# A change to a kernel

A Trainium2 kernel in raw Bass for eight cores. Each change is traced through the code before it is run; then its result is given, and at the end why.

## The inputs

The reference program's inputs, by name, type and shape, before any split over the cores:

~~~text
L0_attn_hidden_states: float32 [8, 2048, 2048]
L0_attn_Wq: float32 [2048, 2048]
L0_attn_Wk: float32 [2048, 2048]
L0_attn_Wv: float32 [2048, 2048]
L0_attn_Wo: float32 [2048, 2048]
L0_ffn_gate_w: float32 [32, 2048]
L0_ffn_Rg: float32 [128, 2048]
L0_ffn_Ru: float32 [128, 2048]
L0_ffn_Rd: float32 [128, 1408]
L0_ffn_Ug: float32 [32, 128, 128]
L0_ffn_Cg: float32 [32, 1408, 128]
L0_ffn_Uu: float32 [32, 128, 128]
L0_ffn_Cu: float32 [32, 1408, 128]
L0_ffn_Ud: float32 [32, 128, 128]
L0_ffn_Cd: float32 [32, 2048, 128]
L0_ffn_s_Rg: float32 [128, 2048]
L0_ffn_s_Ug: float32 [128, 128]
L0_ffn_s_Cg: float32 [2816, 128]
L0_ffn_s_Ru: float32 [128, 2048]
L0_ffn_s_Uu: float32 [128, 128]
L0_ffn_s_Cu: float32 [2816, 128]
L0_ffn_s_Rd: float32 [128, 2816]
L0_ffn_s_Ud: float32 [128, 128]
L0_ffn_s_Cd: float32 [2048, 128]
~~~

## The kernel

This version passes the check below. Parts that the changes do not touch are left out, as marked.

~~~python
import numpy as np
from contextlib import ExitStack
import concourse.bass as bass
import concourse.mybir as mybir
from concourse.bass_utils import run_bass_kernel_spmd
F32 = mybir.dt.float32
BF16 = mybir.dt.bfloat16
U32 = mybir.dt.uint32
AF = mybir.ActivationFunctionType
ALU = mybir.AluOpType
AX = mybir.AxisListType
B, S, H = 8, 2048, 2048
NH, HD = 32, 64
NHC = 16
E, I, R = 32, 1408, 128
NIC = 11
SI, NSC = 2816, 22
QT, NQT = 512, 4
EXPCAP = float(2 ** 30)
NT = 16
MT = 256
NM = 63
NLANE, PERLANE = 4, 16
XW = 260
XW2 = XW // 2
NOWHERE = 1 << 20
def _prep_inputs(ins):
    T = lambda a: np.ascontiguousarray(np.asarray(a).T.astype(np.float32, copy=False))
    d = {}
    d["WqT"] = T(ins["L0_attn_Wq"]); d["WkT"] = T(ins["L0_attn_Wk"])
    d["WvT"] = T(ins["L0_attn_Wv"]); d["WoT"] = T(ins["L0_attn_Wo"])
    d["rowT"] = np.ascontiguousarray(np.concatenate(
        [T(ins["L0_ffn_Rg"]), T(ins["L0_ffn_Ru"]), T(ins["L0_ffn_gate_w"])], axis=1))
    d["RdT"] = T(ins["L0_ffn_Rd"])
    tp = lambda a: np.transpose(np.asarray(a).astype(np.float32, copy=False), (0, 2, 1))
    d["U3T"] = np.ascontiguousarray(np.concatenate(
        [tp(ins["L0_ffn_Ug"]), tp(ins["L0_ffn_Uu"]), tp(ins["L0_ffn_Ud"])], axis=2)).reshape(E * R, 3 * R)
    d["CguT"] = np.ascontiguousarray(np.concatenate(
        [tp(ins["L0_ffn_Cg"]), tp(ins["L0_ffn_Cu"])], axis=2)).reshape(E * R, 2 * I)
    d["CdT"] = np.ascontiguousarray(tp(ins["L0_ffn_Cd"])).reshape(E * R, H)
    d["sRgT"] = T(ins["L0_ffn_s_Rg"]); d["sRuT"] = T(ins["L0_ffn_s_Ru"])
    d["sU3T"] = np.ascontiguousarray(np.concatenate(
        [T(ins["L0_ffn_s_Ug"]), T(ins["L0_ffn_s_Uu"]), T(ins["L0_ffn_s_Ud"])], axis=1))
    d["sCgT"] = T(ins["L0_ffn_s_Cg"]); d["sCuT"] = T(ins["L0_ffn_s_Cu"])
    d["sRdT"] = T(ins["L0_ffn_s_Rd"]); d["sCdT"] = T(ins["L0_ffn_s_Cd"])
    tri = np.tril(np.ones((128, 128), np.float32))
    d["c_trineg"] = -tri
    d["c_compneg"] = tri - 1.0
    d["c_before"] = np.triu(np.ones((128, 128), np.float32), 1)
    d["c_ones"] = np.ones((128, 128), np.float32)
    d["c_ident"] = np.eye(128, dtype=np.float32)
    key = 2 * np.arange(128)[:, None, None] + np.arange(2)[None, :, None]
    d["c_cap"] = np.where(key < np.arange(256)[None, None, :], EXPCAP, 0.0).astype(np.float32).reshape(128, 512)
    rows = lambda a: np.ascontiguousarray(np.broadcast_to(np.asarray(a, np.float32).reshape(1, -1), (128, np.size(a))))
    e = np.arange(E)
    d["c_iota"] = rows(e)
    d["c_tile"] = rows(np.arange(64))
    d["c_thr"] = rows(MT * np.arange(8))
    d["c_upto"] = rows((e[None, :] <= e[:, None]).astype(np.float32))
    p = np.arange(128)
    m = np.arange(NT)
    d["c_dst"] = np.ascontiguousarray((np.arange(4)[None, None, :] * S + m[None, :, None] * 128
                                       + p[:, None, None]).astype(np.float32).reshape(128, 64))
    col = np.zeros((128, 3), np.float32)
    col[:, 0] = p
    col[1:, 1] = E * R
    col[:, 2] = 4 * S + p
    d["c_col"] = col
    return d
DRAM_SHAPES = {
# ... lines 71 to 76 left out
    "c_ident": [128, 128], "c_cap": [128, 512], "c_iota": [128, E], "c_tile": [128, 64], "c_thr": [128, 8],
    "c_upto": [128, E * E], "c_dst": [128, 64], "c_col": [128, 3],
}
NCHUNK = 8
def attention_plan():
    groups = [(hp, qt, g, 256 if g == 2 * qt + 1 else 0)
              for hp in range(NHC) for qt in range(NQT) for g in range(2 * qt + 1, -1, -1)]
    per = len(groups) // NHC
    slots, done = {}, {}
    for hp in range(1, NHC):
        for n in range(4 * NCHUNK):
            c, part = divmod(n, 4)
            s = n * 55 // 32
            slots[(hp - 1) * per + s // 3, s % 3] = (hp, c, part)
            if part == 3:
                done[(hp - 1) * per + s // 3, s % 3] = hp * NCHUNK + c
    return groups, slots, done
GAP = 8
def feed_forward_plan():
# ... lines 96 to 99 left out
            t += GAP
        start[u] = t
        t += NSC if u[0] == "S" else 6
    end = t + 20
    at = {}
    def put(t, place, item):
        at.setdefault(t, {}).setdefault(place, []).append(item)
    for u in units:
# ... lines 108 to 130 left out
    first = start["M", 2]
    for n in range(64 * 16 // 4):
        put(first + n * 4 // 3, 4, ("V", n // 4, n % 4))
    order, ring = [("low", 0, 0, 0, p) for p in range(4)] + [("ranks",)], 0
    order += [("low", 1, 0, 1, p) for p in range(4)] + [("ring", 0, "zg", ("S", 0), 0), ("ring", 1, "zu", ("S", 0), 0)]
    ring = 2
    for t in range(end):
# ... lines 138 to 144 left out
def by_vector(kind, unit, i):
    if kind in ("x", "zd"):
        return True
    return kind == "y" and (i % 2 == 1 if unit[0] == "S" else i in (2, 6))
def build_program():
    nc = bass.Bass("TRN2", target_bir_lowering=False)
    dx = nc.dram_tensor("x", [S, H], F32, kind="ExternalInput").ap()
    dout = nc.dram_tensor("out", [S, H], F32, kind="ExternalOutput").ap()
    dr = {k: nc.dram_tensor(k, shp, F32, kind="ExternalInput").ap() for k, shp in DRAM_SHAPES.items()}
    d_xs = nc.dram_tensor("scr_slots", [64 * MT, XW2], U32, kind="Internal").ap()
    d_y = nc.dram_tensor("scr_y", [4 * S + 128, H], F32, kind="Internal").ap()
    d_v = nc.dram_tensor("scr_v", [S, H], BF16, kind="Internal").ap()
    pz = nc.alloc_psum_tensor("pz", [128, 2048], F32)
    pL = nc.alloc_psum_tensor("pL", [128, 1024], F32)
    po = nc.alloc_psum_tensor("po", [128, 512], F32)
    pq = nc.alloc_psum_tensor("pq", [128, 512], F32)
    bank = [pz.ap()[:, 512 * i:512 * i + 512] for i in range(4)]
# ... lines 162 to 165 left out
    G_BANK, U_BANK, RING, V_BANK, D_BANK = (0, 1), (2, 3), (4, 5), 6, 7
    O_BANK, Q_BANK = 6, 7
    def sb(name, shape, dtype, scope=None):
        if scope is None:
            return nc.alloc_sbuf_tensor(name, shape, dtype)
        return scope.enter_context(nc.sbuf_tensor(name, shape, dtype))
    t_tri = sb("tri", [128, 128], BF16)
    t_comp = sb("comp", [128, 128], BF16)
    t_idb = sb("idb", [128, 128], BF16)
    t_cap = sb("cap", [128, 512], BF16)
    s_wo123 = ExitStack()
    t_wo = [None] + [sb(f"wo{i}", [128, NHC * QT], BF16, s_wo123) for i in range(1, 4)]
    s_wo123.close()
    s_x = ExitStack()
    t_xnF = sb("xnF", [128, NHC * S], BF16, s_x)
    s_ff = ExitStack()
    t_before = sb("before", [128, 128], BF16, s_ff)
# ... lines 183 to 186 left out
    t_dst = sb("dst", [128, 64], F32, s_ff)
# ... lines 188 to 192 left out
    t_w4 = sb("w4", [128, 64], F32, s_ff)
    t_pos = sb("pos", [128, 64], U32, s_ff)
    t_widx = sb("widx", [128, 64], U32, s_ff)
    t_rows = sb("rows", [128, NT * 2 * XW2], U32, s_ff)
    t_xt = [sb(f"xt{i}", [128, 2 * XW2], U32, s_ff) for i in range(6)]
    t_zin = sb("zin", [128, 512], BF16, s_ff)
    t_zz = [sb(f"zz{i}", [128, 1024], BF16, s_ff) for i in range(2)]
# ... lines 200 to 203 left out
    s_zr = ExitStack()
    t_zrow = [sb(f"zrow{i}", [128, 4 * XW2], U32, s_zr) for i in range(2)]
    s_zr.close()
    t_yst = [sb(f"yst{i}", [128, H], F32, s_ff) for i in range(2)]
    t_vst = [sb(f"vst{i}", [128, 512], BF16, s_ff) for i in range(3)]
    s_wv = ExitStack()
    t_wv = [sb(f"wv{i}", [128, NHC * 512], BF16, s_wv) for i in range(2)]
# ... lines 211 to 223 left out
    t_rw = sb("rw", [128, NHC * 288], BF16, s_p)
# ... lines 225 to 238 left out
    t_same = sb("same", [128, 64], F32, s_d)
# ... lines 240 to 251 left out
    s_ff.close()
    s_at = ExitStack()
    t_oF = sb("oF", [128, NHC * S], BF16, s_at)
    t_wo[0] = sb("wo0", [128, NHC * QT], BF16, s_at)
    s_a2 = ExitStack()
    t_w = [sb(n, [128, NHC * 128], BF16, s_a2) for n in ("wq", "wk")]
    t_q = [sb(f"q{i}", [128, S], BF16, s_a2) for i in range(2)]
    t_k = [sb(f"k{i}", [128, S], BF16, s_a2) for i in range(2)]
    t_vtok = [sb(f"vtok{i}", [128, NHC * 128], BF16, s_a2) for i in range(2)]
    t_e = [sb(f"e{i}", [128, 4 * QT], BF16, s_a2) for i in range(3)]
    t_sp = [sb(f"sp{i}", [128, 2 * QT], BF16, s_a2) for i in range(3)]
    t_y = [sb(f"y{i}", [128, 2 * QT], BF16, s_a2) for i in range(2)]
    s_a2.close()
    t_ost = [sb(f"ost{i}", [128, H], F32, s_at) for i in range(3)]
    s_at.close()
    s_x.close()
    sem = nc.alloc_semaphore
    s_const = sem("const_loaded")
    s_rw = sem("row_weights_loaded")
    s_xl = [sem(f"x_loaded{i}") for i in range(3)]
    s_shw = sem("shared_weights_loaded")
    s_init = sem("slots_initialised")
    s_scat = [sem(f"rows_scattered{i}") for i in range(2)]
# ... lines 275 to 277 left out
    s_wcd = [sem(f"cd_loaded{i}") for i in range(NLANE)]
    s_wv = [sem(f"wv_loaded{i}") for i in range(2)]
    s_yst = [sem(f"y_stored{i}") for i in range(2)]
    s_ysc = [sem(f"y_scattered{i}") for i in range(2)]
    s_vst = [sem(f"v_stored{i}") for i in range(3)]
    s_w = [sem(f"w{n}_loaded") for n in "qk"]
    s_vt = [sem(f"vtok_loaded{i}") for i in range(2)]
# ... lines 285 to 287 left out
    s_zero = sem("zero_rows_ready")
# ... lines 289 to 322 left out
    s_vf = sem("v_filled")
    s_ve = sem("v_copied")
    s_pf = sem("chunk_filled")
    s_pe_ = sem("chunk_copied")
# ... lines 327 to 336 left out
    s_of = sem("proj_filled")
    s_oev = sem("proj_copied_by_vector")
    s_oea = sem("proj_copied_by_scalar")
    NCONST = 12 * 16
    NSHARED = 8 * 16
    groups, slots, done = attention_plan()
    K = len(groups)
    PER = K // NHC
    start, order = feed_forward_plan()
    UNITS = [("S", tt) for tt in range(4)] + [("M", i) for i in range(NM)]
    NSTEP = {u: NSC if u[0] == "S" else 6 for u in UNITS}
# ... lines 348 to 354 left out
    for item in order:
# ... lines 356 to 361 left out
    def evicted(n):
        who, before = ring[n]
        return (s_ringv, s_ringa)[who], before + 1
    def gu_read(n):
        o = max(i for i, u in enumerate(UNITS) if step0[u] <= n)
        if n == step0[UNITS[o]] + NSTEP[UNITS[o]] - 1:
            return s_dn, o + 1
        return s_gud, n + 1 - o
    def ordinal(u):
        return UNITS.index(u)
    def lane(i):
        return i % NLANE, i // NLANE
    def width(u, s):
        return 512 if u[0] == "S" or s < 5 else 256
    def ring_fill(pe, n):
        if n >= 2:
            pe.wait_ge(*evicted(n - 2))
    def sp_read(k):
        if groups[k][2] == 0:
            return s_tri, k + 1
        return s_spu, k + 1 - sum(g[2] == 0 for g in groups[:k])
    def feed_forward_done(eng):
        eng.wait_ge(s_ve, 64)
        eng.wait_ge(s_rds, len(UNITS))
        for n in (max(ring) - 1, max(ring)):
            eng.wait_ge(*evicted(n))
        for i in range(2):
            eng.wait_ge(s_yst[i], 16 * 8)
            eng.wait_ge(s_ysc[i], 16 * NM)
        for i in range(3):
            eng.wait_ge(s_vst[i], 16 * len(range(i, 64, 3)))
    def tensor_program(pe):
        pe.wait_ge(s_const, NCONST)
        for m in range(NT + 1):
            if m < NT:
                xn = t_xn[m % 2]
# ... lines 398 to 405 left out
            if m:
# ... lines 407 to 409 left out
                if r == 0:
                    pe.wait_ge(s_rw, 16)
                if r >= 2:
                    pe.wait_ge(s_rowv, r - 1)
# ... lines 414 to 416 left out
                                   t_rw[:, hc * 288:(hc + 1) * 288],
                                   start=(hc == 0), stop=True, skip_group_check=(hc != 0))
                mm.then_inc(s_row, 1)
        pe.wait_ge(s_shw, NSHARED)
        for item in order:
            if item[0] == "low":
                _, n, tt, i, part = item
# ... lines 424 to 444 left out
            elif item[0] == "gate":
# ... lines 446 to 464 left out
                W = zg.shape[1]
# ... lines 466 to 478 left out
            elif item[0] == "down":
# ... lines 480 to 482 left out
                W = 512 if u[0] == "S" else 256
# ... lines 484 to 492 left out
            elif item[0] == "ring":
# ... lines 494 to 515 left out
                elif kind == "zd":
                    pe.wait_ge(s_rds, o + 1)
                    ud = t_su3 if u[0] == "S" else t_u3[lane(u[1])[0]]
                    W = 512 if u[0] == "S" else 256
# ... lines 520 to 531 left out
            elif item[0] == "V":
                _, n, part = item
                ft, m = divmod(n, 16)
                if part == 0:
# ... lines 536 to 538 left out
                    if n:
                        pe.wait_ge(s_ve, n)
                for hc in range(4 * part, 4 * part + 4):
                    mm = pe.matmul(bank[V_BANK], t_xnF[:, hc * S + m * 128: hc * S + m * 128 + 128],
                                   t_wv[ft % 2][:, hc * 512:(hc + 1) * 512],
                                   start=(hc == 0), stop=True, skip_group_check=(hc != 0))
                if part == 3:
                    mm.then_inc(s_vf, 1)
        def piece(hp, c, part):
            n = hp * NCHUNK + c
            i, nt = divmod(c, 4)
            if part == 0:
                if n:
                    pe.wait_ge(s_pe_, n)
                if nt == 0:
                    pe.wait_ge(s_w[i], 16 * (hp + 1))
            for hc in range(4 * part, 4 * part + 4):
                mm = pe.matmul(bank[Q_BANK], t_w[i][:, hc * 128:(hc + 1) * 128],
                               t_xnF[:, hc * S + nt * QT: hc * S + (nt + 1) * QT],
                               start=(hc == 0), stop=True, skip_group_check=(hc != 0))
            if part == 3:
                mm.then_inc(s_pf, 1)
        def z(k):
            hp, qt, g, c0 = groups[k]
            par = hp % 2
            if qt == 0 and g == 1:
                pe.wait_ge(s_pe_, NCHUNK * (hp + 1))
            if k:
                pe.wait_ge(s_e, k)
            for ab in range(2):
                for hs in range(2):
                    p0 = 64 * hs
                    mm = pe.matmul(bank[2 * hs + ab][:, c0:QT],
                                   t_k[par][p0:p0 + 64, g * 256 + ab * 128:g * 256 + ab * 128 + 128],
                                   t_q[par][p0:p0 + 64, qt * QT + c0:(qt + 1) * QT], start=True, stop=True)
            mm.then_inc(s_z, 1)
        def suffix(k):
            hp, qt, g, c0 = groups[k]
            pe.wait_ge(s_n, k + 1)
            if c0 and k:
                pe.wait_ge(s_y2, k)
            sp = t_sp[k % 3]
            for hs in range(2):
                mm = pe.matmul(bank_L[hs][:, c0:QT], t_tri[:], sp[:, 512 * hs + c0:512 * hs + QT],
                               start=c0 > 0, stop=True, skip_group_check=c0 == 0)
            mm.then_inc(s_tri, 1)
        def carry(k):
            hp, qt, g, c0 = groups[k]
            pe.wait_ge(s_y2, k + 1)
            sp = t_sp[k % 3]
            for hs in range(2):
                mm = pe.matmul(bank_L[hs][:, c0:QT], t_comp[:], sp[:, 512 * hs + c0:512 * hs + QT],
                               start=False, stop=True, skip_group_check=True)
            mm.then_inc(s_spu, 1)
# ... lines 593 to 606 left out
                                   start=fresh, stop=True, skip_group_check=not fresh)
            mm.then_inc(s_o, 1)
        feed_forward_done(pe)
        for c in range(NCHUNK):
            for part in range(4):
                piece(0, c, part)
        z(0)
        for k in range(K + 3):
            if (k, 0) in slots:
# ... lines 616 to 641 left out
                               start=(hc == 0), stop=True, skip_group_check=(hc != 0))
            mm.then_inc(s_of, 1)
    def scalar_program(act):
        act.wait_ge(s_const, NCONST)
        for m in range(NT + 2):
            if m < NT:
                st = t_st[m % 2]
                act.wait_ge(s_var, m + 1)
                act.activation(st[:, 3:4], st[:, 2:3], AF.Ln).then_inc(s_lnv, 1)
                act.wait_ge(s_lnv, m + 1)
                act.activation(st[:, 4:5], st[:, 3:4], AF.Exp, scale=-0.5).then_inc(s_rstd, 1)
                act.wait_ge(s_nb, m + 1)
                if m >= 2:
# ... lines 655 to 661 left out
            if m >= 2:
                r = m - 2
                act.wait_ge(s_rowv, r + 1)
                act.activation(t_rows[:].bitcast(BF16).rearrange("p (m k w) -> p m k w", m=NT, k=2)[:, r, :, 0:256],
                               bank[2 + r % 2][:, 0:256].unsqueeze(1).to_broadcast([128, 2, 256]),
                               AF.Copy).then_inc(s_rowa, 1)
        act.wait_ge(s_dl, 1)
        act.activation(t_ex[:], t_dl[:], AF.Exp).then_inc(s_ex, 1)
        for item in order:
            if item[0] == "low" and item[4] == 3:
                _, n, tt, i, part = item
                act.wait_ge(s_low, n + 1)
                if tt:
                    act.wait_ge(s_ring, ring_at[("zg", "zu")[i], ("S", tt - 1), 0] + 1)
                act.activation(t_low[i][:], bank[V_BANK], AF.Copy).then_inc(s_lowe, 1)
            elif item[0] == "gate":
                _, t, u, s = item
                n = step0[u] + s
                W = width(u, s)
# ... lines 681 to 684 left out
            elif item[0] == "ring" and not by_vector(*item[2:]):
# ... lines 686 to 689 left out
                if kind in ("zg", "zu", "z"):
                    dst = t_zz[o % 2][:, 0:512] if kind in ("zg", "z") else t_zz[o % 2][:, 512:1024]
                    if o >= 2:
                        act.wait_ge(s_up, step0[UNITS[o - 1]])
                    act.activation(dst, bank[b], AF.Copy).then_inc(s_ringa, 1)
                else:
                    copy_y(act, u, i, b, s_ringa)
        def evict(n):
            hp, c = divmod(n, NCHUNK)
            act.wait_ge(s_pf, n + 1)
            if c < 4:
                act.activation(t_q[hp % 2][:, c * QT:(c + 1) * QT], bank[Q_BANK], AF.Copy, scale=0.125).then_inc(s_pe_, 1)
            else:
                act.activation(t_k[hp % 2][:, (c - 4) * QT:(c - 3) * QT].rearrange("p (g t n) -> p g t n", g=2, t=2),
                               bank[Q_BANK].rearrange("p (g n t) -> p g t n", g=2, t=2), AF.Copy).then_inc(s_pe_, 1)
        def e_of(k):
            c0 = groups[k][3]
            act.wait_ge(s_z, k + 1)
            if k >= 3:
                act.wait_ge(s_o, k - 2)
            act.activation(t_e[k % 3][:].rearrange("p (c q) -> p c q", c=4)[:, :, c0:],
                           pz.ap().rearrange("p (c q) -> p c q", c=4)[:, :, c0:], AF.Exp).then_inc(s_e, 1)
        def ln_of(k):
            c0 = groups[k][3]
            sp = t_sp[k % 3][:].rearrange("p (t q) -> p t q", t=2)[:, :, c0:]
            act.wait_ge(s_t, k + 1)
            act.activation(sp, sp, AF.Ln, bias=1.0).then_inc(s_n, 1)
        def y_of(k):
            c0 = groups[k][3]
            act.wait_ge(s_tri, k + 1)
            if k >= 2:
                act.wait_ge(s_att, k - 1)
            act.activation(t_y[k % 2][:].rearrange("p (t q) -> p t q", t=2)[:, :, c0:],
                           pair_L.rearrange("p (t q) -> p t q", t=2)[:, :, c0:], AF.Exp).then_inc(s_y2, 1)
        for c in range(NCHUNK):
            evict(c)
        for k in range(K + 2):
            if k < K:
                e_of(k)
# ... lines 729 to 738 left out
        for n in range(0, 64, 2):
            tc, ft = divmod(n, 4)
            act.wait_ge(s_of, n + 1)
            if tc >= 3 and ft == 0:
                act.wait_ge(s_ost[tc % 3], 16 * (tc // 3))
            act.activation(t_ost[tc % 3][:, ft * QT:(ft + 1) * QT], bank[n % 4], AF.Copy).then_inc(s_oea, 1)
    def y_rows(u, i):
        return 4 * u[1] + i // 4 if u[0] == "S" else 16 + 2 * u[1] + i // 4
    def y_stored(n):
        return (s_yst[n % 2], 16 * (n // 2 + 1)) if n < 16 else (s_ysc[n % 2], 16 * ((n - 16) // 2 + 1))
    def copy_y(eng, u, i, b, done_sem):
        n = y_rows(u, i)
        slot = n % 2
        if n >= 2:
            eng.wait_ge(*y_stored(n - 2))
        else:
            eng.wait_ge(s_init, 32 * 16)
        dst = t_yst[slot][:, (i % 4) * 512:(i % 4) * 512 + 512]
        if u[0] == "M":
            wt = t_xt[u[1] % 6][:].bitcast(F32)[:, (i // 4) * XW2 + 129:(i // 4) * XW2 + 130]
        if done_sem is s_ringa:
            if u[0] == "S":
                eng.activation(dst, bank[b], AF.Copy).then_inc(s_ringa, 1)
            else:
                eng.activation(dst, bank[b], AF.Copy, scale=wt).then_inc(s_ringa, 1)
        elif u[0] == "S":
            eng.tensor_copy(dst, bank[b]).then_inc(s_ringv, 1)
        else:
            eng.tensor_scalar(dst, bank[b], wt, None, op0=ALU.mult).then_inc(s_ringv, 1)
    def vector_program(v):
        n = 0
        v.wait_ge(s_const, NCONST)
        def stats(m, n):
            xb, st6, st = t_x[m % 3], t_st6[m % 2], t_st[m % 2]
            v.wait_ge(s_xl[m % 3], 16 * (m // 3 + 1))
            if m >= 2:
                v.wait_ge(s_norm, m - 1)
            for q in range(4):
                ins = v.bn_stats(st6[:, 6 * q:6 * q + 6], xb[:, q * 512:(q + 1) * 512])
            ins.then_inc(s_vec, 1); n += 1
            v.wait_ge(s_vec, n)
            v.bn_aggr(st[:, 0:2], st6[:]).then_inc(s_vec, 1); n += 1
            v.wait_ge(s_vec, n)
            v.tensor_scalar(st[:, 2:3], st[:, 1:2], 1e-5, None, op0=ALU.add).then_inc(s_var, 1)
            return n
# ... lines 784 to 804 left out
                            t_lg[:, r * E:(r + 1) * E]).then_inc(s_vec, 1); n += 1
        top3 = t_top[:].rearrange("p (m c) -> p m c", m=NT)
        mk = lambda a: a[:].rearrange("p (m k) -> p m k", m=NT)
        v.wait_ge(s_norm, NT)
        v.wait_ge(s_trB, NT)
        v.wait_ge(s_row, NT)
        v.wait_ge(s_vec, n)
# ... lines 812 to 867 left out
        v.wait_ge(s_vec, n)
        v.tensor_reduce(t_ej[:], big3(64, E), axis=AX.X, op=ALU.add).then_inc(s_vec, 1); n += 1
        v.wait_ge(s_vec, n)
        la = lambda a: a[:].rearrange("p (l r) -> p l r", l=NLANE)
        v.tensor_tensor(la(t_same)[:, :, 1:], la(t_ej)[:, :, 1:], la(t_ej)[:, :, 0:PERLANE - 1], op=ALU.is_equal)
        v.memset(la(t_same)[:, :, 0:1], 0.0)
        v.tensor_scalar(t_wi[:], t_ej[:], float(E - 1), float(R), op0=ALU.min, op1=ALU.mult).then_inc(s_vec, 1); n += 1
        v.wait_ge(s_vec, n)
        v.tensor_scalar(t_wi[:], t_wi[:], t_col[:, 0:1], None, op0=ALU.add).then_inc(s_vec, 1); n += 1
        v.wait_ge(s_vec, n)
        v.scalar_tensor_tensor(t_wif[:], t_same[:], t_col[:, 1:2], t_wi[:], op0=ALU.mult, op1=ALU.add).then_inc(s_vec, 1); n += 1
        v.wait_ge(s_vec, n)
        v.tensor_copy(t_widx[:], t_wif[:]).then_inc(s_widx, 1)
        for item in order:
            if item[0] == "gate":
                _, t, u, s = item
                k = step0[u] + s
                W = width(u, s)
# ... lines 886 to 891 left out
            elif item[0] == "down" and item[3] == NSTEP[item[2]] - 1:
                _, t, u, s = item
                o = ordinal(u)
                W = 512 if u[0] == "S" else 256
# ... lines 896 to 899 left out
            elif item[0] == "ring" and by_vector(*item[2:]):
# ... lines 901 to 908 left out
                elif kind == "zd":
                    W = 512 if u[0] == "S" else 256
# ... lines 911 to 945 left out
        def att(k):
            c0 = groups[k][3]
            v.wait_ge(s_y2, k + 1)
            e = t_e[k % 3][:].rearrange("p (h t q) -> p h t q", h=2, t=2)[:, :, :, c0:]
            y = t_y[k % 2][:].rearrange("p (h q) -> p h q", h=2)[:, :, c0:]
            v.tensor_tensor(e, e, y.unsqueeze(2).to_broadcast([128, 2, 2, QT - c0]),
                            op=ALU.mult).then_inc(s_att, 1)
        def close(k):
            hp, qt, g, c0 = groups[k]
            v.wait_ge(s_o, k + 1)
            v.tensor_copy(t_oF[:, hp * S + qt * QT: hp * S + (qt + 1) * QT], bank[O_BANK]).then_inc(s_oc, 1)
# ... lines 957 to 963 left out
        for m in range(1, 64, 2):
            tc, ft = divmod(m, 4)
            v.wait_ge(s_of, m + 1)
            if tc >= 3 and ft == 1:
                v.wait_ge(s_ost[tc % 3], 16 * (tc // 3))
            v.tensor_copy(t_ost[tc % 3][:, ft * QT:(ft + 1) * QT], bank[m % 4]).then_inc(s_oev, 1)
    def gpsimd_program(g):
        last_weight_row, last_slot, last_y_row = g.to_reg(E * R - 1), g.to_reg(64 * MT - 1), g.to_reg(4 * S + 127)
        for dst, src in ((t_tri, "c_trineg"), (t_comp, "c_compneg"), (t_idb, "c_ident"), (t_cap, "c_cap"),
                         (t_before, "c_before"), (t_ones, "c_ones"), (t_iota, "c_iota"), (t_tile, "c_tile"),
                         (t_thr, "c_thr"), (t_upto, "c_upto"), (t_dst, "c_dst"), (t_col, "c_col")):
            g.dma_start(dst[:], dr[src]).then_inc(s_const, 16)
        g.dma_start(t_rw[:].rearrange("p (c f) -> p c f", c=NHC),
                    dr["rowT"].rearrange("(c p) f -> p c f", c=NHC)).then_inc(s_rw, 16)
        for i in range(2):
            g.memset(t_zrow[i][:], 0).then_inc(s_zero, 1)
        g.wait_ge(s_zero, 2)
        for i in range(2):
            g.memset(t_zrow[i][:].rearrange("p (r w) -> p r w", r=4)[:, :, 128:129], NOWHERE).then_inc(s_zero, 1)
        g.wait_ge(s_zero, 4)
        g.wait_ge(s_const, NCONST)
        g.tensor_copy(t_zrow[0][:, 128:129], t_col[:, 2:3]).then_inc(s_zero, 1)
        for i, name in enumerate(("sRgT", "sRuT")):
            g.dma_start(t_srgu[i][:].rearrange("p (c f) -> p c f", c=NHC),
                        dr[name].rearrange("(c p) f -> p c f", c=NHC)).then_inc(s_shw, 16)
        g.dma_start(t_su3[:], dr["sU3T"]).then_inc(s_shw, 16)
        g.dma_start(t_scg[:], dr["sCgT"]).then_inc(s_shw, 16)
        g.dma_start(t_scu[:], dr["sCuT"]).then_inc(s_shw, 16)
        g.dma_start(t_srd[:].rearrange("p (c f) -> p c f", c=NSC),
                    dr["sRdT"].rearrange("(c p) f -> p c f", c=NSC)).then_inc(s_shw, 16)
# ... lines 994 to 996 left out
        def gather(dst, table, i, done_sem):
            la, r = lane(i)
            j = la * PERLANE + r
            g.indirect_dma_start(out=dst[la][:], out_offset=None, in_=dr[table],
                                 in_offset=bass.IndirectOffsetOnAxis(ap=t_widx[:, j:j + 1], axis=0),
                                 bounds_check=last_weight_row, oob_is_err=False).then_inc(done_sem[la], 16)
        def scatter(k, m):
            g.indirect_dma_start(out=d_xs, out_offset=bass.IndirectOffsetOnAxis(ap=t_pos[:, 4 * m + k:4 * m + k + 1], axis=0),
                                 in_=t_rows[:, (2 * m + k % 2) * XW2:(2 * m + k % 2 + 1) * XW2], in_offset=None,
                                 bounds_check=last_slot, oob_is_err=False).then_inc(s_scat[k % 2], 16)
# ... lines 1007 to 1030 left out
        for item in order:
# ... lines 1032 to 1042 left out
            if item[0] == "ring" and item[3][0] == "M" and item[2] == "y" and item[4] % 4 == 3:
                _, n, kind, u, i = item
                half = i // 4
                slot = y_rows(u, i) % 2
                for q in range(4 * half, 4 * half + 4):
                    g.wait_ge(*evicted(ring_at["y", u, q]))
                idx = t_xt[u[1] % 6][:, half * XW2 + 128:half * XW2 + 129]
                g.indirect_dma_start(out=d_y, out_offset=bass.IndirectOffsetOnAxis(ap=idx, axis=0),
                                     in_=t_yst[slot][:], in_offset=None,
                                     bounds_check=last_y_row, oob_is_err=False).then_inc(s_ysc[slot], 16)
                if i == 7 and u[1] + NLANE < NM:
                    gather(t_cd, "CdT", u[1] + NLANE, s_wcd)
            if item[0] == "V" and item[2] == 3 and item[1] in (15, 31):
                g.wait_ge(s_vf, item[1] + 1)
                load_wv(g, item[1] // 16 + 2)
        feed_forward_done(g)
        passes = [dx] + [d_y[k * S:(k + 1) * S, :] for k in range(4)]
        nacc = 0
        for hp in range(NHC):
            for i, name in enumerate(("WqT", "WkT")):
                if hp:
                    g.wait_ge(s_pf, (hp - 1) * NCHUNK + 4 * i + 4)
                g.dma_start(t_w[i][:].rearrange("p (c f) -> p c f", c=NHC),
                            dr[name][:, hp * 128:(hp + 1) * 128].rearrange("(c p) f -> p c f", c=NHC)
                            ).then_inc(s_w[i], 16)
            for _ in range(5):
                a, r = divmod(nacc, NT)
                if r == 0 and a:
# ... lines 1071 to 1084 left out
            g.dma_start(dout[tc * 128:(tc + 1) * 128, :], t_ost[tc % 3][:], accum_op=ALU.add).then_inc(s_ost[tc % 3], 16)
        for i in range(3):
            g.wait_ge(s_ost[i], 16 * len(range(i, NT, 3)))
    def load_wv(g, ft):
        g.dma_start(t_wv[ft % 2][:].rearrange("p (c f) -> p c f", c=NHC),
                    dr["WvT"][:, ft * 512:(ft + 1) * 512].rearrange("(c p) f -> p c f", c=NHC)).then_inc(s_wv[ft % 2], 16)
    def load_wo(g, ft):
        g.dma_start(t_wo[ft][:].rearrange("p (c f) -> p c f", c=NHC),
                    dr["WoT"][:, ft * 512:(ft + 1) * 512].rearrange("(c p) f -> p c f", c=NHC)).then_inc(s_wo[ft], 16)
    def sync_program(sp):
        for m in range(NT):
            if m >= 3:
                sp.wait_ge(s_norm, m - 2)
            sp.dma_start(t_x[m % 3][:], dx[m * 128:(m + 1) * 128, :]).then_inc(s_xl[m % 3], 16)
        sp.wait_ge(s_zero, 5)
        for i in range(32):
            sp.dma_start(d_xs.rearrange("(p r) w -> p r w", p=128)[:, 4 * i:4 * i + 4, :],
                         t_zrow[0 if i == 0 else 1][:].rearrange("p (r w) -> p r w", r=4)).then_inc(s_init, 16)
        def load_slots(i):
            la, r = lane(i)
            j = la * PERLANE + r
            if i >= 6:
                for q in (3, 7):
                    sp.wait_ge(*y_stored(y_rows(("M", i - 6), q)))
            sp.dma_start(t_xt[i % 6][:].rearrange("p (h w) -> p h w", h=2),
                         d_xs[j * MT:(j + 1) * MT, :].rearrange("(h p) w -> p h w", h=2)).then_inc(s_xt[i % 6], 16)
        for item in order:
            if item[0] == "ring" and item[3][0] == "S" and item[2] == "y" and item[4] % 4 == 3:
                _, n, kind, u, i = item
                slot = y_rows(u, i) % 2
                for q in range(i - 3, i + 1):
                    sp.wait_ge(*evicted(ring_at["y", u, q]))
                r0 = u[1] * QT + (i // 4) * 128
                sp.dma_start(dout[r0:r0 + 128, :], t_yst[slot][:]).then_inc(s_yst[slot], 16)
            if item[0] == "ring" and item[2] == "x":
                i = item[3][1]
# ... lines 1121 to 1133 left out
        for hp in range(NHC):
# ... lines 1135 to 1142 left out
        def _(e):
            tensor_program(e)
        @block.scalar
        def _(e):
            scalar_program(e)
        @block.vector
        def _(e):
            vector_program(e)
        @block.gpsimd
        def _(e):
            gpsimd_program(e)
        @block.sync
        def _(e):
            sync_program(e)
    return nc
def kernel(**inputs):
    x = np.asarray(inputs["L0_attn_hidden_states"], dtype=np.float32)
    host = _prep_inputs(inputs)
    nc = build_program()
    in_maps = []
    for c in range(8):
        m = {"x": np.ascontiguousarray(x[c])}
        m.update(host)
        in_maps.append(m)
    res_ = run_bass_kernel_spmd(nc, in_maps, core_ids=list(range(8)))
    return np.stack([res_.results[c]["out"] for c in range(8)], axis=0)
~~~

## The check

Each version is built for the chip and then run in the instruction-level simulator with its race detector on. The run must end, and the outputs must be finite and agree with the reference within bounds. A version can fail by a data race, a semaphore race, a deadlock, NaN or inf, wrong values, a read of memory that it has not written, or a refusal by the build. The simulator fills memory that was never written with NaN and refuses most reads of bytes that still belong to an earlier tile. The race detector takes semaphore waits and drains, with what follows from them, as order. Queue order serves between TensorE's matmuls and transposes, except in the row-tile case below; on another engine it does not order a compute instruction's write after an earlier compute instruction's read, whatever the distance. It also counts as data races, when nothing orders them, two engines on one PSUM bank and 32-partition quadrant, reads included; two matmuls from different row tiles of one tiling mode into one bank and quadrant; and two Pool instructions in which different Q7 cores both read or both write the same 16 partitions, the cores being counted from each operand's start partition. A wait on an engine's compute instruction covers its earlier compute instructions. Most reads of SBUF or PSUM bytes last written under another tensor's name are refused, padding included.

## Change 1, to the kernel above

~~~diff
--- before.py
+++ after.py
@@ -20,9 +20,10 @@
 NT = 16
 MT = 256
 NM = 63
-NLANE, PERLANE = 4, 16
-XW = 260
+NLANE, PERLANE = 3, 21
+XW = 288
 XW2 = XW // 2
+FF_BYTES = 69056
 NOWHERE = 1 << 20
 def _prep_inputs(ins):
     T = lambda a: np.ascontiguousarray(np.asarray(a).T.astype(np.float32, copy=False))
@@ -100,7 +101,7 @@
             t += GAP
         start[u] = t
         t += NSC if u[0] == "S" else 6
-    end = t + 20
+    end = t + 32
     at = {}
     def put(t, place, item):
         at.setdefault(t, {}).setdefault(place, []).append(item)
@@ -131,6 +132,8 @@
     first = start["M", 2]
     for n in range(64 * 16 // 4):
         put(first + n * 4 // 3, 4, ("V", n // 4, n % 4))
+    for n in range(32):
+        put(first + 256 * 4 // 3 + 1 + n, 4, ("first", n // 4, n % 4))
     order, ring = [("low", 0, 0, 0, p) for p in range(4)] + [("ranks",)], 0
     order += [("low", 1, 0, 1, p) for p in range(4)] + [("ring", 0, "zg", ("S", 0), 0), ("ring", 1, "zu", ("S", 0), 0)]
     ring = 2
@@ -193,6 +196,9 @@
     t_w4 = sb("w4", [128, 64], F32, s_ff)
     t_pos = sb("pos", [128, 64], U32, s_ff)
     t_widx = sb("widx", [128, 64], U32, s_ff)
+    s_r = ExitStack()
+    t_yst = [None, None] + [sb(f"yst{i}", [128, H], F32, s_r) for i in (2, 3)]
+    s_r.close()
     t_rows = sb("rows", [128, NT * 2 * XW2], U32, s_ff)
     t_xt = [sb(f"xt{i}", [128, 2 * XW2], U32, s_ff) for i in range(6)]
     t_zin = sb("zin", [128, 512], BF16, s_ff)
@@ -204,7 +210,7 @@
     s_zr = ExitStack()
     t_zrow = [sb(f"zrow{i}", [128, 4 * XW2], U32, s_zr) for i in range(2)]
     s_zr.close()
-    t_yst = [sb(f"yst{i}", [128, H], F32, s_ff) for i in range(2)]
+    t_yst[0:2] = [sb(f"yst{i}", [128, H], F32, s_ff) for i in range(2)]
     t_vst = [sb(f"vst{i}", [128, 512], BF16, s_ff) for i in range(3)]
     s_wv = ExitStack()
     t_wv = [sb(f"wv{i}", [128, NHC * 512], BF16, s_wv) for i in range(2)]
@@ -252,21 +258,25 @@
     s_ff.close()
     s_at = ExitStack()
     t_oF = sb("oF", [128, NHC * S], BF16, s_at)
-    t_wo[0] = sb("wo0", [128, NHC * QT], BF16, s_at)
     s_a2 = ExitStack()
+    sb("pad", [128, FF_BYTES // 2 - NHC * S], BF16, s_a2)
     t_w = [sb(n, [128, NHC * 128], BF16, s_a2) for n in ("wq", "wk")]
-    t_q = [sb(f"q{i}", [128, S], BF16, s_a2) for i in range(2)]
-    t_k = [sb(f"k{i}", [128, S], BF16, s_a2) for i in range(2)]
+    t_q = [sb("q0", [128, S], BF16, s_a2)]
+    t_k = [sb("k0", [128, S], BF16, s_a2)]
+    t_q += [sb("q1", [128, S], BF16, s_a2)]
+    t_k += [sb("k1", [128, S], BF16, s_a2)]
     t_vtok = [sb(f"vtok{i}", [128, NHC * 128], BF16, s_a2) for i in range(2)]
     t_e = [sb(f"e{i}", [128, 4 * QT], BF16, s_a2) for i in range(3)]
     t_sp = [sb(f"sp{i}", [128, 2 * QT], BF16, s_a2) for i in range(3)]
     t_y = [sb(f"y{i}", [128, 2 * QT], BF16, s_a2) for i in range(2)]
+    t_wo[0] = sb("wo0", [128, NHC * QT], BF16, s_a2)
     s_a2.close()
     t_ost = [sb(f"ost{i}", [128, H], F32, s_at) for i in range(3)]
     s_at.close()
     s_x.close()
     sem = nc.alloc_semaphore
     s_const = sem("const_loaded")
+    s_ident = sem("identity_loaded")
     s_rw = sem("row_weights_loaded")
     s_xl = [sem(f"x_loaded{i}") for i in range(3)]
     s_shw = sem("shared_weights_loaded")
@@ -278,7 +288,7 @@
     s_wcd = [sem(f"cd_loaded{i}") for i in range(NLANE)]
     s_wv = [sem(f"wv_loaded{i}") for i in range(2)]
     s_yst = [sem(f"y_stored{i}") for i in range(2)]
-    s_ysc = [sem(f"y_scattered{i}") for i in range(2)]
+    s_ysc = [sem(f"y_scattered{i}") for i in range(4)]
     s_vst = [sem(f"v_stored{i}") for i in range(3)]
     s_w = [sem(f"w{n}_loaded") for n in "qk"]
     s_vt = [sem(f"vtok_loaded{i}") for i in range(2)]
@@ -337,7 +347,7 @@
     s_of = sem("proj_filled")
     s_oev = sem("proj_copied_by_vector")
     s_oea = sem("proj_copied_by_scalar")
-    NCONST = 12 * 16
+    NCONST = 11 * 16
     NSHARED = 8 * 16
     groups, slots, done = attention_plan()
     K = len(groups)
@@ -387,11 +397,12 @@
             eng.wait_ge(*evicted(n))
         for i in range(2):
             eng.wait_ge(s_yst[i], 16 * 8)
-            eng.wait_ge(s_ysc[i], 16 * NM)
+        for n in range(16 + 2 * NM - 4, 16 + 2 * NM):
+            eng.wait_ge(*y_stored(n))
         for i in range(3):
             eng.wait_ge(s_vst[i], 16 * len(range(i, 64, 3)))
     def tensor_program(pe):
-        pe.wait_ge(s_const, NCONST)
+        pe.wait_ge(s_ident, 16)
         for m in range(NT + 1):
             if m < NT:
                 xn = t_xn[m % 2]
@@ -417,6 +428,23 @@
                                    t_rw[:, hc * 288:(hc + 1) * 288],
                                    start=(hc == 0), stop=True, skip_group_check=(hc != 0))
                 mm.then_inc(s_row, 1)
+        def piece(hp, c, part):
+            n = hp * NCHUNK + c
+            i, nt = divmod(c, 4)
+            if part == 0:
+                if n:
+                    pe.wait_ge(s_pe_, n)
+                else:
+                    pe.wait_ge(s_ve, 64)
+                if nt == 0:
+                    pe.wait_ge(s_w[i], 16 * (hp + 1))
+            for hc in range(4 * part, 4 * part + 4):
+                mm = pe.matmul(bank[V_BANK] if hp == 0 else bank[Q_BANK], t_w[i][:, hc * 128:(hc + 1) * 128],
+                               t_xnF[:, hc * S + nt * QT: hc * S + (nt + 1) * QT],
+                               start=(hc == 0), stop=True, skip_group_check=(hc != 0))
+            if part == 3:
+                mm.then_inc(s_pf, 1)
+        pe.wait_ge(s_const, NCONST)
         pe.wait_ge(s_shw, NSHARED)
         for item in order:
             if item[0] == "low":
@@ -544,20 +572,8 @@
                                    start=(hc == 0), stop=True, skip_group_check=(hc != 0))
                 if part == 3:
                     mm.then_inc(s_vf, 1)
-        def piece(hp, c, part):
-            n = hp * NCHUNK + c
-            i, nt = divmod(c, 4)
-            if part == 0:
-                if n:
-                    pe.wait_ge(s_pe_, n)
-                if nt == 0:
-                    pe.wait_ge(s_w[i], 16 * (hp + 1))
-            for hc in range(4 * part, 4 * part + 4):
-                mm = pe.matmul(bank[Q_BANK], t_w[i][:, hc * 128:(hc + 1) * 128],
-                               t_xnF[:, hc * S + nt * QT: hc * S + (nt + 1) * QT],
-                               start=(hc == 0), stop=True, skip_group_check=(hc != 0))
-            if part == 3:
-                mm.then_inc(s_pf, 1)
+            elif item[0] == "first":
+                piece(0, item[1], item[2])
         def z(k):
             hp, qt, g, c0 = groups[k]
             par = hp % 2
@@ -607,9 +623,6 @@
                                    start=fresh, stop=True, skip_group_check=not fresh)
             mm.then_inc(s_o, 1)
         feed_forward_done(pe)
-        for c in range(NCHUNK):
-            for part in range(4):
-                piece(0, c, part)
         z(0)
         for k in range(K + 3):
             if (k, 0) in slots:
@@ -642,7 +655,6 @@
                                start=(hc == 0), stop=True, skip_group_check=(hc != 0))
             mm.then_inc(s_of, 1)
     def scalar_program(act):
-        act.wait_ge(s_const, NCONST)
         for m in range(NT + 2):
             if m < NT:
                 st = t_st[m % 2]
@@ -667,6 +679,14 @@
                                AF.Copy).then_inc(s_rowa, 1)
         act.wait_ge(s_dl, 1)
         act.activation(t_ex[:], t_dl[:], AF.Exp).then_inc(s_ex, 1)
+        def evict(n):
+            hp, c = divmod(n, NCHUNK)
+            act.wait_ge(s_pf, n + 1)
+            if c < 4:
+                act.activation(t_q[hp % 2][:, c * QT:(c + 1) * QT], bank[V_BANK if hp == 0 else Q_BANK], AF.Copy, scale=0.125).then_inc(s_pe_, 1)
+            else:
+                act.activation(t_k[hp % 2][:, (c - 4) * QT:(c - 3) * QT].rearrange("p (g t n) -> p g t n", g=2, t=2),
+                               bank[V_BANK if hp == 0 else Q_BANK].rearrange("p (g n t) -> p g t n", g=2, t=2), AF.Copy).then_inc(s_pe_, 1)
         for item in order:
             if item[0] == "low" and item[4] == 3:
                 _, n, tt, i, part = item
@@ -694,14 +714,8 @@
                     act.activation(dst, bank[b], AF.Copy).then_inc(s_ringa, 1)
                 else:
                     copy_y(act, u, i, b, s_ringa)
-        def evict(n):
-            hp, c = divmod(n, NCHUNK)
-            act.wait_ge(s_pf, n + 1)
-            if c < 4:
-                act.activation(t_q[hp % 2][:, c * QT:(c + 1) * QT], bank[Q_BANK], AF.Copy, scale=0.125).then_inc(s_pe_, 1)
-            else:
-                act.activation(t_k[hp % 2][:, (c - 4) * QT:(c - 3) * QT].rearrange("p (g t n) -> p g t n", g=2, t=2),
-                               bank[Q_BANK].rearrange("p (g n t) -> p g t n", g=2, t=2), AF.Copy).then_inc(s_pe_, 1)
+            elif item[0] == "first" and item[2] == 3:
+                evict(item[1])
         def e_of(k):
             c0 = groups[k][3]
             act.wait_ge(s_z, k + 1)
@@ -721,8 +735,6 @@
                 act.wait_ge(s_att, k - 1)
             act.activation(t_y[k % 2][:].rearrange("p (t q) -> p t q", t=2)[:, :, c0:],
                            pair_L.rearrange("p (t q) -> p t q", t=2)[:, :, c0:], AF.Exp).then_inc(s_y2, 1)
-        for c in range(NCHUNK):
-            evict(c)
         for k in range(K + 2):
             if k < K:
                 e_of(k)
@@ -744,15 +756,23 @@
             act.activation(t_ost[tc % 3][:, ft * QT:(ft + 1) * QT], bank[n % 4], AF.Copy).then_inc(s_oea, 1)
     def y_rows(u, i):
         return 4 * u[1] + i // 4 if u[0] == "S" else 16 + 2 * u[1] + i // 4
+    def y_buffer(n):
+        return n % 2 if n < 16 else n % 4
     def y_stored(n):
-        return (s_yst[n % 2], 16 * (n // 2 + 1)) if n < 16 else (s_ysc[n % 2], 16 * ((n - 16) // 2 + 1))
+        return (s_yst[n % 2], 16 * (n // 2 + 1)) if n < 16 else (s_ysc[n % 4], 16 * ((n - 16) // 4 + 1))
+    def y_before(n):
+        before = [k for k in range(n) if y_buffer(k) == y_buffer(n)]
+        return before[-1] if before else None
     def copy_y(eng, u, i, b, done_sem):
         n = y_rows(u, i)
-        slot = n % 2
-        if n >= 2:
-            eng.wait_ge(*y_stored(n - 2))
+        slot = y_buffer(n)
+        if y_before(n) is not None:
+            eng.wait_ge(*y_stored(y_before(n)))
+        elif n < 2:
+            eng.wait_ge(s_init, 32 * 16)
         else:
-            eng.wait_ge(s_init, 32 * 16)
+            for k in range(2):
+                eng.wait_ge(s_scat[k], 16 * 2 * NT)
         dst = t_yst[slot][:, (i % 4) * 512:(i % 4) * 512 + 512]
         if u[0] == "M":
             wt = t_xt[u[1] % 6][:].bitcast(F32)[:, (i // 4) * XW2 + 129:(i // 4) * XW2 + 130]
@@ -767,7 +787,6 @@
             eng.tensor_scalar(dst, bank[b], wt, None, op0=ALU.mult).then_inc(s_ringv, 1)
     def vector_program(v):
         n = 0
-        v.wait_ge(s_const, NCONST)
         def stats(m, n):
             xb, st6, st = t_x[m % 3], t_st6[m % 2], t_st[m % 2]
             v.wait_ge(s_xl[m % 3], 16 * (m // 3 + 1))
@@ -805,6 +824,7 @@
                             t_lg[:, r * E:(r + 1) * E]).then_inc(s_vec, 1); n += 1
         top3 = t_top[:].rearrange("p (m c) -> p m c", m=NT)
         mk = lambda a: a[:].rearrange("p (m k) -> p m k", m=NT)
+        v.wait_ge(s_const, NCONST)
         v.wait_ge(s_norm, NT)
         v.wait_ge(s_trB, NT)
         v.wait_ge(s_row, NT)
@@ -868,7 +888,8 @@
         v.wait_ge(s_vec, n)
         v.tensor_reduce(t_ej[:], big3(64, E), axis=AX.X, op=ALU.add).then_inc(s_vec, 1); n += 1
         v.wait_ge(s_vec, n)
-        la = lambda a: a[:].rearrange("p (l r) -> p l r", l=NLANE)
+        la = lambda a: a[:, 0:NM].rearrange("p (l r) -> p l r", l=NLANE)
+        v.memset(t_same[:, NM:64], 0.0)
         v.tensor_tensor(la(t_same)[:, :, 1:], la(t_ej)[:, :, 1:], la(t_ej)[:, :, 0:PERLANE - 1], op=ALU.is_equal)
         v.memset(la(t_same)[:, :, 0:1], 0.0)
         v.tensor_scalar(t_wi[:], t_ej[:], float(E - 1), float(R), op0=ALU.min, op1=ALU.mult).then_inc(s_vec, 1); n += 1
@@ -969,12 +990,13 @@
             v.tensor_copy(t_ost[tc % 3][:, ft * QT:(ft + 1) * QT], bank[m % 4]).then_inc(s_oev, 1)
     def gpsimd_program(g):
         last_weight_row, last_slot, last_y_row = g.to_reg(E * R - 1), g.to_reg(64 * MT - 1), g.to_reg(4 * S + 127)
-        for dst, src in ((t_tri, "c_trineg"), (t_comp, "c_compneg"), (t_idb, "c_ident"), (t_cap, "c_cap"),
+        g.dma_start(t_idb[:], dr["c_ident"]).then_inc(s_ident, 16)
+        g.dma_start(t_rw[:].rearrange("p (c f) -> p c f", c=NHC),
+                    dr["rowT"].rearrange("(c p) f -> p c f", c=NHC)).then_inc(s_rw, 16)
+        for dst, src in ((t_tri, "c_trineg"), (t_comp, "c_compneg"), (t_cap, "c_cap"),
                          (t_before, "c_before"), (t_ones, "c_ones"), (t_iota, "c_iota"), (t_tile, "c_tile"),
                          (t_thr, "c_thr"), (t_upto, "c_upto"), (t_dst, "c_dst"), (t_col, "c_col")):
             g.dma_start(dst[:], dr[src]).then_inc(s_const, 16)
-        g.dma_start(t_rw[:].rearrange("p (c f) -> p c f", c=NHC),
-                    dr["rowT"].rearrange("(c p) f -> p c f", c=NHC)).then_inc(s_rw, 16)
         for i in range(2):
             g.memset(t_zrow[i][:], 0).then_inc(s_zero, 1)
         g.wait_ge(s_zero, 2)
@@ -1043,7 +1065,7 @@
             if item[0] == "ring" and item[3][0] == "M" and item[2] == "y" and item[4] % 4 == 3:
                 _, n, kind, u, i = item
                 half = i // 4
-                slot = y_rows(u, i) % 2
+                slot = y_buffer(y_rows(u, i))
                 for q in range(4 * half, 4 * half + 4):
                     g.wait_ge(*evicted(ring_at["y", u, q]))
                 idx = t_xt[u[1] % 6][:, half * XW2 + 128:half * XW2 + 129]
@@ -1055,16 +1077,17 @@
             if item[0] == "V" and item[2] == 3 and item[1] in (15, 31):
                 g.wait_ge(s_vf, item[1] + 1)
                 load_wv(g, item[1] // 16 + 2)
+            if item[0] == "V" and item[2] == 3 and item[1] == 47:
+                g.wait_ge(s_vf, 48)
+                for i in range(2):
+                    load_qk(g, 0, i)
         feed_forward_done(g)
         passes = [dx] + [d_y[k * S:(k + 1) * S, :] for k in range(4)]
         nacc = 0
         for hp in range(NHC):
-            for i, name in enumerate(("WqT", "WkT")):
-                if hp:
-                    g.wait_ge(s_pf, (hp - 1) * NCHUNK + 4 * i + 4)
-                g.dma_start(t_w[i][:].rearrange("p (c f) -> p c f", c=NHC),
-                            dr[name][:, hp * 128:(hp + 1) * 128].rearrange("(c p) f -> p c f", c=NHC)
-                            ).then_inc(s_w[i], 16)
+            for i in range(2 if hp else 0):
+                g.wait_ge(s_pf, (hp - 1) * NCHUNK + 4 * i + 4)
+                load_qk(g, hp, i)
             for _ in range(5):
                 a, r = divmod(nacc, NT)
                 if r == 0 and a:
@@ -1085,6 +1108,10 @@
             g.dma_start(dout[tc * 128:(tc + 1) * 128, :], t_ost[tc % 3][:], accum_op=ALU.add).then_inc(s_ost[tc % 3], 16)
         for i in range(3):
             g.wait_ge(s_ost[i], 16 * len(range(i, NT, 3)))
+    def load_qk(g, hp, i):
+        g.dma_start(t_w[i][:].rearrange("p (c f) -> p c f", c=NHC),
+                    dr[("WqT", "WkT")[i]][:, hp * 128:(hp + 1) * 128].rearrange("(c p) f -> p c f", c=NHC)
+                    ).then_inc(s_w[i], 16)
     def load_wv(g, ft):
         g.dma_start(t_wv[ft % 2][:].rearrange("p (c f) -> p c f", c=NHC),
                     dr["WvT"][:, ft * 512:(ft + 1) * 512].rearrange("(c p) f -> p c f", c=NHC)).then_inc(s_wv[ft % 2], 16)
@@ -1111,7 +1138,7 @@
         for item in order:
             if item[0] == "ring" and item[3][0] == "S" and item[2] == "y" and item[4] % 4 == 3:
                 _, n, kind, u, i = item
-                slot = y_rows(u, i) % 2
+                slot = y_buffer(y_rows(u, i))
                 for q in range(i - 3, i + 1):
                     sp.wait_ge(*evicted(ring_at["y", u, q]))
                 r0 = u[1] * QT + (i // 4) * 128
~~~

### Trace

1. Hunks in diff order.
 - NLANE/PERLANE 4,16 to 3,21; XW 260 to 288, so XW2 130 to 144; new FF_BYTES 69056. These reshape t_rows, t_xt, t_zrow and d_xs.
 - feed_forward_plan: `end = t + 32`, and 32 "first" items.
 - yst2 and yst3 are laid over the start of t_rows; t_yst[0:2] are as before.
 - wo0 goes to the end of s_a2; a pad precedes wq, wk, q0, k0, q1, k1.
 - s_ident is new, NCONST is 11*16, and s_ysc has four semaphores.
 - feed_forward_done waits on the last four y rows.
 - `piece` and `evict` for hp 0 move into the ordered phase on V_BANK (6).
 - The s_const waits move on PE, ScalarE and VectorE.
 - y_buffer and y_before are added; copy_y, scatter and store slots follow them.
 - `la` covers 63 columns, with a memset of t_same[:, 63:64].
 - Pool loads t_idb and t_rw first; load_qk(0) follows s_vf 48.

2. Constants. The Pool tuple now holds tri, comp, cap, before, ones, iota, tile, thr, upto, dst, col: 11, matching NCONST. PE's early loop waits s_ident 16 and s_rw 16, then s_const before the ordered items. VectorE waits s_const before it reads `top3`. Pool waits it before `g.tensor_copy(t_zrow[0][:, 128:129], t_col[:, 2:3])`. The early middles of the ScalarE and VectorE loops are left out; no printed early line reads a constant other than t_idb or t_rw.

3. Lanes. lane(0) = (0,0) gives j=0; lane(31) = (1,10) gives j=31; lane(62) = (2,20) gives j=62. All 63 tiles are hit once and t_widx has 64 columns. 3*21 = 63 makes the rearrange legal. The memset of column 63, the is_equal columns and the r=0 memset are disjoint writes. The following `t_wi` increment is on the same engine, and its wait precedes the read of t_same. The Cd gather uses u+NLANE on the same lane, after the evictions of u's y rows. The other gathers are left out.

4. Y buffers. Rows 0..15 use n%2, later rows n%4. n=16 waits row 14, s_yst[0] at 128; n=17 waits row 15; n=18 and 19 have no predecessor and wait both s_scat at 16*2*16 = 512. Each s_scat takes two k times 16 m, 32 scatters of 16, so 512 is the full total and every read of t_rows has landed. n=20 waits row 16, s_ysc[0] at 16. n=141 waits row 137, s_ysc[1] at 16*(121//4+1) = 496. The final waits for 138..141 ask 31, 31, 32 and 32 increments; the 126 scatters divide as 32, 32, 31, 31 over n%4 = 0, 1, 2, 3, so all can be met. yst2+yst3 are 16,384 bytes, inside t_rows' 16*2*144*4 = 18,432. This aliasing is ordered.

5. Early Q/K projection. V items end at first+340; "first" items run first+342 to first+373. M units from 2 on take 61*6 = 366 ticks at least, so with the 32-tick tail the plan reaches about first+398; the plan's loop body is left out. Piece 0 waits s_ve 64, so bank 6 is free of V. Each next chunk waits s_pe_ n, and ScalarE's evict waits s_pf n+1. Could O_BANK 6 collide with the last evict? z(0) has qt 0, g 1 and waits s_pe_ 8 before any attention output. Piece for hp 1 also starts at s_pe_ 8. The queues carry the items in the same order, so no cycle shows.

6. SBUF for that phase. The pad is 34528-32768 = 1760 bf16, so wq starts 69,056 bytes into the s_ff base. wq, wk, q0 and k0 take 16,384 bytes, exactly the size of wv0. wv0's last readers are V 32..47, covered by Pool's `g.wait_ge(s_vf, 48)`. That wv0 begins at 69,056 cannot be formed, since some s_ff lines are left out. The verdict does not rest on it.

7. Space at the attention end. s_x base: 256*3+1024 = 1,792; xnF 65,536. s_a2 ends at 69,056 + 8,192 + 16,384 + 8,192 + 12,288 + 6,144 + 4,096 + 16,384 = 140,736. The sum is 208,064 bytes, below the 212,992 that the Trainium skill's SBUF page gives as usable. wo0 starts at 124,352, beyond ost's end at 90,112. ost's writers wait s_of, which follows PE's last attention work.

8. The wider slot row. Under XW2=130 a row was 128 data words, one index (word 128) and one weight (word 129): nothing spare. Under 144, words 130..143 are new. Which line writes them? For d_xs, `g.memset(t_zrow[i][:], 0)` clears whole rows and the sync stores cover all 144 words. For t_rows the printed writer is ScalarE's `[:, r, :, 0:256]`, words 0..127. Index and weight are written in omitted unchanged lines, which under the old width had only words 128 and 129 to fill.

9. Is the pad read? The scatter takes `in_=t_rows[:, (2 * m + k % 2) * XW2:(2 * m + k % 2 + 1) * XW2]`, all 144 words. For k=0, m=0 it reads words 0..143 of each partition, with 130..143 among them. The last, m=15, k odd, reads 4464..4607. No hunk adds a memset of t_rows or narrows the scatter. Two other tenants seen there, yst2 and yst3, are written after the scatters. So 56 bytes per row are read with no visible writer.

10. Could it be harmless? Consumers use words 0..127, 128 and 129 of t_xt, so the pad alters no value. The check, however, counts a read of unwritten memory as failure, padding included in its provenance rule. Only a whole-row initialisation inside omitted lines would close this, and the old width gave no cause for one. The uint32 type could let the fill pass unseen.

11. Weighing. Buffers, semaphore totals, banks and lanes close. The unwritten words of t_rows are met on every schedule at the first scatter, before any Y or attention work. wv0's offset remains uncheckable and would come later. The forecast is a refused read of never-written memory in the slot scatter.

Verdict before the run: it reads memory that it has not written, or goes out of bounds (chance of passing: 30 in 100).

### Result

The version read memory that it had not written, or went out of bounds.

~~~text
RuntimeError: Attempt to read data for sbuf tensor rows (id: 30) accessed memory that's partially uninitialized
~~~

## Trying a fix

Steps 8 to 10 found it: the message's tensor `rows` is `t_rows`, "partially uninitialized" in words 130..143 of each 144-word row. This repair must write these words before every scatter; VectorE's start precedes the writes of words 0..129, and likely the scatters' waits.

~~~diff
--- before.py
+++ after.py
@@ -788,4 +788,5 @@
     def vector_program(v):
         n = 0
+        v.memset(t_rows[:].rearrange("p (r w) -> p r w", w=XW2)[:, :, 130:XW2], 0)
         def stats(m, n):
             xb, st6, st = t_x[m % 3], t_st6[m % 2], t_st[m % 2]
~~~

The memset fills 14 words in each of the 32 rows and touches no data, index or weight word. ScalarE's row writes follow later VectorE increments, and the scatters need positions likely made by VectorE, so waits cover it without a new count. No space is added. The remaining risk is a hidden second fault: the unprinted `wv0` offset, or a left-out wait that does not follow VectorE. Chance of passing: 82 in 100.

The patched version passed the check.

The run confirms that filling words 130 to 143 removes the refused read; the patched version was not run on a chip. The words become defined, so this is a cure. It keeps the whole change and costs one VectorE memset before the first `stats`. That this start precedes the writes of words 128 and 129 is a guess at left-out lines, stated as fact; the memset shares no word with them. The waits that put the memset before the scatters are in left-out lines too; the run reported no race there. The place before VectorE's moved `v.wait_ge(s_const, NCONST)` would likely serve too.

## Why change 1 failed

The rule comes from the check: a DMA's read of SBUF that the version has not written is refused, whether or not anything later uses the value. A DMA that reads a row whole therefore needs a writer for each word of it. The old `XW = 260` protected these lines, since its rows had no spare word.

A chip would probably only move stale bytes into padding, though some readers of `t_xt` are left out.

The trace in hindsight. The forecast before the run was right. Steps 8 and 9 decided it. Recounted and sound: 11 constants, 18,432 bytes, thresholds 496 and 512, final scatter counts 31, 31, 32 and 32, 208,064 bytes, words 4464 to 4607.

One statement is false: step 1 says that the `s_const` waits move on PE, ScalarE and VectorE, but on ScalarE the diff deletes `act.wait_ge(s_const, NCONST)` and adds none. This is not the fault: no printed ScalarE line reads a tile that `s_const` covers, and the patched version keeps the deletion. Step 8's claim that the omitted lines fill only words 128 and 129 was an inference, and the message and the passing run support it. Step 11's "before any Y or attention work" rested on left-out Pool lines: the printed `copy_y` for rows 0 and 1 waits only `s_init`, so that order is not shown.

Step 6 left open where wv0 begins; the patched version keeps that layout, which shows that it raises no fault in the simulator but does not show the offset. Step 4's aliasing also stands there.

To carry over. When a row is widened and an instruction still reads it whole, list the writer of every added word before the first such read, even if no consumer uses the padding.
